# Window one-hots for the edge counts: key comparison moved to paired fp16 tensor_tensor operations, with the key pattern held in agg

A Trainium2 kernel in raw Bass, reviewed for correctness before it was run.

## The reference

~~~python
import numpy as np
import jax
import jax.numpy as jnp
def _softmax(x, axis=-1):
    return jax.nn.softmax(x, axis=axis)
def _gelu(x):
    return jax.nn.gelu(x, approximate=True)
def _silu(x):
    return jax.nn.silu(x)
def _sigmoid(x):
    return jax.nn.sigmoid(x)
def _layernorm(x, axis=-1, eps=1e-05):
    m = jnp.mean(x, axis=axis, keepdims=True)
    v = jnp.var(x, axis=axis, keepdims=True)
    return (x - m) / jnp.sqrt(v + eps)
def _scatter_add(tgt, idx, src, axis=0):
    return tgt.at[idx].add(src)
def _segment_sum(src, seg, n):
    return jax.ops.segment_sum(src, seg, n)
kernel_name = 'mk_gnn_resnorm_d4_gnn_r32_14f152'
def setup_inputs(seed: int=0):
    np.random.seed(seed)
    _w = jnp.asarray
    def _rec_inputs():
        import jax
        import jax.numpy as jnp
        _gk = jax.random.key(seed)
        x = -0.0001006 + 1 * jax.random.normal(jax.random.fold_in(_gk, 1), (3125, 96), jnp.float32)
        _s = jax.random.randint(jax.random.fold_in(_gk, 2), (50000,), 0, 3125, jnp.int32)
        _d = jax.random.randint(jax.random.fold_in(_gk, 3), (50000,), 0, 3125, jnp.int32)
        _loop = jnp.arange(3125, dtype=jnp.int32)
        src = jnp.concatenate([_s, _d, _loop])
        dst = jnp.concatenate([_d, _s, _loop])
        _o = jnp.argsort(dst, stable=True)
        src = src[_o]
        dst = dst[_o]
        edge_attr_96 = 5.93493e-05 + 1.00006 * jax.random.normal(jax.random.fold_in(_gk, 12), (103125, 96), jnp.float32)
        return (x, src, dst, edge_attr_96)
    x, src, dst, edge_attr_96 = _rec_inputs()
    def _L0_gnn_setup():
        import jax, jax.numpy as jnp
        import numpy as np
        N_NODES = 50000
        N_EDGES = 25000
        D = 96
        key = jax.random.key(seed)
        k_x, k_src, k_dst, k_ws, k_wn = jax.random.split(key, 5)
        x = jax.random.normal(k_x, (N_NODES, D), dtype=jnp.float32)
        src = jax.random.randint(k_src, (N_EDGES,), 0, N_NODES, dtype=jnp.int32)
        dst = jax.random.randint(k_dst, (N_EDGES,), 0, N_NODES, dtype=jnp.int32)
        W_self = jax.random.normal(k_ws, (D, D), dtype=jnp.float32) / np.sqrt(D)
        W_neigh = jax.random.normal(k_wn, (D, D), dtype=jnp.float32) / np.sqrt(D)
        b = jnp.zeros((D,), dtype=jnp.float32)
        return {'x': x, 'src': src, 'dst': dst, 'W_self': W_self, 'W_neigh': W_neigh, 'b': b}
    _L0_gnn_all = _L0_gnn_setup()
    _L0_gnn_in = {k: v for k, v in _L0_gnn_all.items() if k in ('W_self', 'W_neigh', 'b')}
    del _L0_gnn_all
    def _L1_gnn_setup():
        import jax, jax.numpy as jnp
        import numpy as np
        N_NODES = 50000
        N_EDGES = 25000
        IN_DIM = 96
        NUM_HEADS = 8
        HEAD_DIM = IN_DIM // NUM_HEADS
        key = jax.random.key(seed)
        ks = jax.random.split(key, 11)
        s = 1.0 / np.sqrt(IN_DIM)
        return {'x': jax.random.normal(ks[0], (N_NODES, IN_DIM), dtype=jnp.float32), 'edge_index': jax.random.randint(ks[1], (2, N_EDGES), 0, N_NODES, dtype=jnp.int64), 'edge_attr': jax.random.normal(ks[2], (N_EDGES, IN_DIM), dtype=jnp.float32), 'Wq': jax.random.normal(ks[3], (IN_DIM, IN_DIM), dtype=jnp.float32) * s, 'bq': jax.random.normal(ks[4], (IN_DIM,), dtype=jnp.float32) * s, 'Wk': jax.random.normal(ks[5], (IN_DIM, IN_DIM), dtype=jnp.float32) * s, 'bk': jax.random.normal(ks[6], (IN_DIM,), dtype=jnp.float32) * s, 'We': jax.random.normal(ks[7], (IN_DIM, IN_DIM), dtype=jnp.float32) * s, 'be': jax.random.normal(ks[8], (IN_DIM,), dtype=jnp.float32) * s, 'Wv': jax.random.normal(ks[9], (IN_DIM, IN_DIM), dtype=jnp.float32) * s, 'bv': jax.random.normal(ks[10], (IN_DIM,), dtype=jnp.float32) * s}
    _L1_gnn_all = _L1_gnn_setup()
    _L1_gnn_in = {k: v for k, v in _L1_gnn_all.items() if k in ('Wq', 'bq', 'Wk', 'bk', 'We', 'be', 'Wv', 'bv')}
    del _L1_gnn_all
    def _L2_gnn_setup():
        import jax, jax.numpy as jnp
        import numpy as np
        N_NODES = 50000
        N_EDGES = 25000
        IN_FEATS = 96
        OUT_FEATS = 96
        key = jax.random.key(seed)
        k1, k2, k3, k4, k5 = jax.random.split(key, 5)
        feat = jax.random.normal(k1, (N_NODES, IN_FEATS), dtype=jnp.float32)
        weight = jax.random.normal(k2, (IN_FEATS, OUT_FEATS), dtype=jnp.float32) * 0.05
        bias = jax.random.normal(k3, (OUT_FEATS,), dtype=jnp.float32) * 0.05
        src = jax.random.randint(k4, (N_EDGES,), 0, N_NODES, dtype=jnp.int64 if jax.config.jax_enable_x64 else jnp.int32)
        dst = jax.random.randint(k5, (N_EDGES,), 0, N_NODES, dtype=jnp.int64 if jax.config.jax_enable_x64 else jnp.int32)
        return {'feat': feat, 'weight': weight, 'bias': bias, 'src': src, 'dst': dst}
    _L2_gnn_all = _L2_gnn_setup()
    _L2_gnn_in = {k: v for k, v in _L2_gnn_all.items() if k in ('weight', 'bias')}
    del _L2_gnn_all
    def _L3_gnn_setup():
        import jax, jax.numpy as jnp
        import numpy as np
        N_NODES = 50000
        N_EDGES = 25000
        D_IN = 96
        D_OUT = 96
        key = jax.random.key(seed)
        k1, k2, k3, k4, k5, k6 = jax.random.split(key, 6)
        x = jax.random.normal(k1, (N_NODES, D_IN), dtype=jnp.float32)
        edge_index = jax.random.randint(k2, (2, N_EDGES), 0, N_NODES, dtype=jnp.int32)
        W_lin = jax.random.normal(k3, (D_OUT, D_IN), dtype=jnp.float32) * 0.1
        b_lin = jax.random.normal(k4, (D_OUT,), dtype=jnp.float32) * 0.1
        W_root = jax.random.normal(k5, (D_OUT, D_IN), dtype=jnp.float32) * 0.1
        b_root = jax.random.normal(k6, (D_OUT,), dtype=jnp.float32) * 0.1
        return {'x': x, 'edge_index': edge_index, 'W_lin': W_lin, 'b_lin': b_lin, 'W_root': W_root, 'b_root': b_root}
    _L3_gnn_all = _L3_gnn_setup()
    _L3_gnn_in = {k: v for k, v in _L3_gnn_all.items() if k in ('W_lin', 'b_lin', 'W_root', 'b_root')}
    del _L3_gnn_all
    return {'x': x, 'src': src, 'dst': dst, 'edge_attr_96': edge_attr_96, 'L0_gnn_W_self': _L0_gnn_in['W_self'], 'L0_gnn_W_neigh': _L0_gnn_in['W_neigh'], 'L0_gnn_b': _L0_gnn_in['b'], 'L1_gnn_Wq': _L1_gnn_in['Wq'], 'L1_gnn_bq': _L1_gnn_in['bq'], 'L1_gnn_Wk': _L1_gnn_in['Wk'], 'L1_gnn_bk': _L1_gnn_in['bk'], 'L1_gnn_We': _L1_gnn_in['We'], 'L1_gnn_be': _L1_gnn_in['be'], 'L1_gnn_Wv': _L1_gnn_in['Wv'], 'L1_gnn_bv': _L1_gnn_in['bv'], 'L2_gnn_weight': _L2_gnn_in['weight'], 'L2_gnn_bias': _L2_gnn_in['bias'], 'L3_gnn_W_lin': _L3_gnn_in['W_lin'], 'L3_gnn_b_lin': _L3_gnn_in['b_lin'], 'L3_gnn_W_root': _L3_gnn_in['W_root'], 'L3_gnn_b_root': _L3_gnn_in['b_root']}
def reference(x, src, dst, edge_attr_96, L0_gnn_W_self, L0_gnn_W_neigh, L0_gnn_b, L1_gnn_Wq, L1_gnn_bq, L1_gnn_Wk, L1_gnn_bk, L1_gnn_We, L1_gnn_be, L1_gnn_Wv, L1_gnn_bv, L2_gnn_weight, L2_gnn_bias, L3_gnn_W_lin, L3_gnn_b_lin, L3_gnn_W_root, L3_gnn_b_root):
    import jax
    import jax.numpy as jnp
    def _L0_gnn_ref(x, src, dst, W_self, W_neigh, b):
        import jax, jax.numpy as jnp
        import numpy as np
        N_NODES = 50000
        N_EDGES = 25000
        D = 96
        n = x.shape[0]
        msg = x[src]
        neigh_sum = jax.ops.segment_sum(msg, dst, num_segments=n)
        deg = jax.ops.segment_sum(jnp.ones(src.shape, x.dtype), dst, num_segments=n)
        h_neigh = neigh_sum / jnp.maximum(deg, 1.0)[:, None]
        return x @ W_self + h_neigh @ W_neigh + b
    def _L1_gnn_ref(x, edge_index, edge_attr, Wq, bq, Wk, bk, We, be, Wv, bv):
        import jax, jax.numpy as jnp
        import numpy as np
        N_NODES = 50000
        N_EDGES = 25000
        IN_DIM = 96
        NUM_HEADS = 8
        HEAD_DIM = IN_DIM // NUM_HEADS
        N = x.shape[0]
        H, D = (NUM_HEADS, HEAD_DIM)
        Q_h = (x @ Wq + bq).reshape(N, H, D)
        K_h = (x @ Wk + bk).reshape(N, H, D)
        V_h = (x @ Wv + bv).reshape(N, H, D)
        E = (edge_attr @ We + be).reshape(-1, H, D)
        src_idx = edge_index[0]
        dst_idx = edge_index[1]
        src = K_h[src_idx]
        dest = Q_h[dst_idx]
        score = src * dest / jnp.sqrt(jnp.asarray(D, x.dtype))
        score = score * E
        score = jnp.exp(jnp.clip(score.sum(-1, keepdims=True), -5.0, 5.0))
        msg = V_h[src_idx] * score
        wV = jax.ops.segment_sum(msg, dst_idx, num_segments=N)
        Z = jax.ops.segment_sum(score, dst_idx, num_segments=N)
        h_out = wV / (Z + 1e-06)
        return h_out.reshape(N, H * D)
    def _L2_gnn_ref(feat, weight, bias, src, dst):
        import jax, jax.numpy as jnp
        import numpy as np
        N_NODES = 50000
        N_EDGES = 25000
        IN_FEATS = 96
        OUT_FEATS = 96
        N = feat.shape[0]
        ones = jnp.ones(src.shape, dtype=feat.dtype)
        out_deg = jnp.clip(jax.ops.segment_sum(ones, src, num_segments=N), 1.0)
        in_deg = jnp.clip(jax.ops.segment_sum(ones, dst, num_segments=N), 1.0)
        feat_n = feat * (out_deg ** (-0.5))[:, None]
        agg = jax.ops.segment_sum(feat_n[src], dst, num_segments=N)
        rst = agg @ weight
        rst = rst * (in_deg ** (-0.5))[:, None]
        return rst + bias
    def _L3_gnn_ref(x, edge_index, W_lin, b_lin, W_root, b_root):
        import jax, jax.numpy as jnp
        import numpy as np
        N_NODES = 50000
        N_EDGES = 25000
        D_IN = 96
        D_OUT = 96
        src, dst = (edge_index[0], edge_index[1])
        n = x.shape[0]
        deg = jax.ops.segment_sum(jnp.ones(src.shape[0], dtype=x.dtype), dst, num_segments=n)
        dinv = jax.lax.rsqrt(jnp.maximum(deg, 1.0))
        norm = dinv[src] * dinv[dst]
        h = x @ W_lin.T + b_lin
        msgs = h[src] * norm[:, None]
        agg = jax.ops.segment_sum(msgs, dst, num_segments=n)
        out = agg + x @ W_root.T + b_root
        return jax.nn.relu(out)
    edge_index = jnp.stack([src, dst])
    x = _layernorm(x + _L0_gnn_ref(x, src, dst, L0_gnn_W_self, L0_gnn_W_neigh, L0_gnn_b), axis=-1)
    x = _layernorm(x + _L1_gnn_ref(x, edge_index, edge_attr_96, L1_gnn_Wq, L1_gnn_bq, L1_gnn_Wk, L1_gnn_bk, L1_gnn_We, L1_gnn_be, L1_gnn_Wv, L1_gnn_bv), axis=-1)
    x = _layernorm(x + _L2_gnn_ref(x, L2_gnn_weight, L2_gnn_bias, src, dst), axis=-1)
    x = _layernorm(x + _L3_gnn_ref(x, edge_index, L3_gnn_W_lin, L3_gnn_b_lin, L3_gnn_W_root, L3_gnn_b_root), axis=-1)
    return x
_drawn_inputs = setup_inputs
def setup_inputs(seed=0):
    import zlib
    import numpy as np
    out = dict(_drawn_inputs(seed))
    spreads = {'L0_gnn_b': (0.0, 0.1)}
    factors = {}
    for name, (base, spread) in spreads.items():
        noise = np.random.default_rng([zlib.crc32(name.encode()), seed]).standard_normal(out[name].shape)
        drawn = base * np.exp(spread * noise) if base else spread * noise
        out[name] = jnp.asarray(drawn.astype(out[name].dtype))
    for name, factor in factors.items():
        out[name] = (out[name] * factor).astype(out[name].dtype)
    return out
~~~

## The kernel before

This version passed the check below.

Parts that the change does not touch are left out, as marked.

~~~python
import concourse.bass as bass
from concourse import mybir
from contextlib import ExitStack
def residual_gnn_kernel(nc, x_in, src_in, dst_in, ea_in, w_self, w_neigh, w_kvq, w_edge, w_gcn, w_lin_root, out, n_nodes, n_edges):
    fp32, bf16, i32 = mybir.dt.float32, mybir.dt.bfloat16, mybir.dt.int32
    fp16, u8 = mybir.dt.float16, mybir.dt.uint8
    ALU, ACT, AX = mybir.AluOpType, mybir.ActivationFunctionType, mybir.AxisListType.X
    P = 128
    D = 96
    H = 8
    HD = D // H
    NB = x_in.shape[0] // P
    NR = NB * P
    NT = src_in.shape[1]
    G = 5
    CG = 6
    CT = G * CG
    C = NT // CT
    HT = CT // 2
    KV_RING = 6
    EA_RING = 3
    USED0 = KV_RING + 1
    LAG = 2
    QSCALE = float(HD) ** -0.5
    PAD_DST = 1 << 20
    LAST_BASE = NR - P
    PASSES_MAX = (n_nodes - 1) // P + 1
    NH = (n_nodes + P - 1) // P
    SW = 16
    BT = 3
    BC = NT // BT
    NP = NB // 2
    KV_PIECES = 4
    KEYS = NH * SW
    ACT_H = 15
    ctx = ExitStack()
    with ctx:
        def sb(name, shape, dt=fp32):
            return ctx.enter_context(nc.sbuf_tensor(name, shape, dt))
        def pb(name, shape, dt=fp32):
            return ctx.enter_context(nc.psum_tensor(name, shape, dt))
        def sem(name):
            return ctx.enter_context(nc.semaphore(name))
        kv_tab = nc.dram_tensor("kv_tab", [NR, 2 * D], fp32, kind="Internal").ap()
        q_tab = nc.dram_tensor("q_tab", [NR, 3 * D], bf16, kind="Internal").ap()
        t2_tab = nc.dram_tensor("t2_tab", [NR, D], fp32, kind="Internal").ap()
        t3_tab = nc.dram_tensor("t3_tab", [NR, D], fp32, kind="Internal").ap()
        WA = D + 1
        WT = D + H
        sums = {0: nc.dram_tensor("sum0", [NR, WA], fp32, kind="Internal").ap(),
                1: nc.dram_tensor("sum1", [NR, WT], fp32, kind="Internal").ap(),
                2: nc.dram_tensor("sum2", [NR, WA], fp32, kind="Internal").ap(),
                3: nc.dram_tensor("sum3", [NR, WA], fp32, kind="Internal").ap()}
        tables = {0: x_in, 2: t2_tab, 3: t3_tab}
        def rows(ap):
            return ap.rearrange("(b p) d -> p b d", p=P)
        ident = sb("ident", [P, P])
        ident_b = sb("ident_b", [P, P], bf16)
        iota_i = sb("iota_i", [P, P], i32)
        iota_f = sb("iota_f", [P, P])
        key_i = sb("key_i", [P, KEYS], i32)
        iota_h = sb("iota_h", [P, KEYS], fp16)
        ones = sb("ones", [P, P])
        iota_6 = sb("iota_6", [P, P, 2 * BT], bf16)
        lo_h = sb("lo_h", [P, NT], bf16)
        zero_b = sb("zero_b", [P, P], bf16)
        first_f = sb("first_f", [1, BC])
        first_i = sb("first_i", [1, BC + 2], i32)
        degsum = sb("degsum", [P, 1])
        bad_f = sb("bad_f", [1, 1])
        bad_i = sb("bad_i", [1, 1], i32)
        carry = sb("carry", [P, BC])
        carry_h = sb("carry_h", [P, BC], bf16)
        outpart = sb("outpart", [P, NH])
        src_all = sb("src_all", [P, NT], i32)
        dst_all = sb("dst_all", [P, NT], i32)
        dst_f = sb("dst_f", [P, NT])
        slot0 = sb("slot0", [P, NT])
        slot = sb("slot", [P, NT])
        key = slot
        cmin = sb("cmin", [P, 2 * C])
        cred = sb("cred", [C, 2])
        cwide = sb("cwide", [C, 2, P])
        base0 = sb("base0", [P, C])
        base_f = sb("base_f", [1, C])
        base_i = sb("base_i", [1, C + 1], i32)
        span_f = sb("span_f", [1, C])
        span_m = sb("span_m", [1, 1])
        span_i = sb("span_i", [1, 1], i32)
        xa = sb("xa", [P, NB, D])
        ya = sb("ya", [P, NB, D])
        agg = sb("agg", [P, NB, WT])
        stat = sb("stat", [P, 6, NB])
        outdeg = sb("outdeg", [P, NB])
        indeg = sb("indeg", [P, NB])
        dinv_out = sb("dinv_out", [P, NB])
        dinv_in = sb("dinv_in", [P, NB])
        parts = sb("parts", [P, NB, 3 * D + 2], bf16)
        MID, LOW, HIGH, ONE = 0, D, 2 * D, 3 * D
        counts = sb("counts", [P, NH, NH * P], u8)
        area = sb("area", [P, NB * 3 * D])
        kv_new = area[:, 0:NB * 2 * D].rearrange("p (b d) -> p b d", d=2 * D)
        at = 0
        def carve(n):
            nonlocal at
            at += n
            return area[:, at - n:at]
        kv = carve(KV_RING * G * 2 * D).rearrange("p (r g d) -> p r g d", r=KV_RING, g=G)
        rows_a = area[:, 0:KV_RING * G * WA].rearrange("p (r g d) -> p r g d", r=KV_RING, g=G)
        prod = carve(2 * G * D).rearrange("p (u n) -> p u n", u=2)
        oh = (agg[:, :, :].rearrange("p b d -> p (b d)")[:, 0:2 * G * P]
              .rearrange("p (u g n) -> p u g n", u=2, g=G))
        ea = (ya[:, :, :].rearrange("p b d -> p (b d)")[:, 0:EA_RING * G * P]
              .rearrange("p (r n) -> p r n", r=EA_RING))
        r3 = area[:, NH * P:][:, 0:NB * D].rearrange("p (b d) -> p b d", d=D)
        block_b = area[:, 0:NH * P].bitcast(bf16).rearrange("p (u h n) -> p u h n", u=2, h=NH)
        BR = 4
        key_oh = area[:, 0:BR * BT * KEYS // 2].bitcast(bf16).rearrange("p (u t n) -> p u t n", u=BR, t=BT)
        lo_oh = area[:, BR * BT * KEYS // 2:][:, 0:BR * BT * P].bitcast(bf16).rearrange("p (u n t) -> p u n t", u=BR, n=P)
        carry_oh = area[:, BR * BT * (KEYS // 2 + P):][:, 0:NH * BC // 2].bitcast(bf16).rearrange("p (h c) -> p h c", h=NH)
        w_self_t = sb("w_self_t", [D + 1, D])
        w_neigh_t = sb("w_neigh_t", [D, D])
        w_kvq_t = sb("w_kvq_t", [D + 1, 3 * D])
        w_edge_t = sb("w_edge_t", [D + 1, D])
        w_gcn_t = sb("w_gcn_t", [D + 1, D])
        w_lr_t = sb("w_lr_t", [D + 1, 2 * D])
        xs = sb("xs", [P, 2, 4, D])
        xT = sb("xT", [D + 1, 2, 4 * P])
        bn = sb("bn", [P, NB, 6])
        idx = sb("idx", [P, 2, HT], i32)
        oh_b = sb("oh_b", [P, 2, G, P], bf16)
        ohT = sb("ohT", [P, 2, G, P], bf16)
        q_land = sb("q_land", [P, 3 * D], bf16)
        q_win = sb("q_win", [P, 3 * D], bf16)
        sc = sb("sc", [P, 2, G * H])
        msg = sb("msg", [P, 2, G, WT])
        flush = sb("flush", [P, WT])
        lo_f = dst_f
        oh_hi = sb("oh_hi", [P, 2, G, NB], bf16)
        bank = [pb(f"bank{i}", [P, 512]) for i in range(8)]
        E_ps = [bank[0], bank[1]]
        Q_ps = [bank[2], bank[3]]
        T_ps = [bank[4][:, :].bitcast(bf16), bank[5][:, :].bitcast(bf16)]
        acc = bank[6]
        N_t = [bank[0], bank[1]]
        N_o = [bank[2], bank[3]]
        N_4 = [bank[2], bank[3], bank[6], bank[7]]
        N_2 = [bank[4], bank[5]]
        s_in_x, s_in_e, s_in_w, s_zeroed = sem("in_x"), sem("in_e"), sem("in_w"), sem("zeroed")
        s_zeros = sem("zeros_ready")
        s_pool = sem("pool_step")
# ... lines 152 to 155 left out
        s_deg_oh, s_deg_mm = sem("deg_onehot"), sem("deg_summed")
        b_clear, b_oh, b_mm, b_wr = (sem("counts_clear"), sem("window_onehot"), sem("window_summed"),
                                            sem("window_written"))
        d_go, d_cv, d_ca, d_mm, d_ea, d_st, d_ev = (sem("dense_parts"), sem("dense_block_dve"), sem("dense_block_act"),
# ... lines 160 to 178 left out
        L = {k: Agg(k) for k in range(4)}
        A = L[1]
# ... lines 181 to 192 left out
        NL = 18
# ... lines 194 to 196 left out
        SPLIT = 4
# ... lines 198 to 217 left out
        def _(sp):
            sp.dma_start(dst_all[:, :], dst_in).then_inc(s_in_e, 16)
            sp.dma_start(src_all[:, :], src_in).then_inc(s_in_e, 16)
            sp.dma_start(xa[:, :, :], rows(x_in)).then_inc(s_in_x, 16)
            for t, w in ((w_self_t, w_self), (w_neigh_t, w_neigh), (w_kvq_t, w_kvq), (w_edge_t, w_edge),
# ... lines 223 to 225 left out
            for k in range(4):
                w = sums[k].shape[1]
                sp.dma_start(sums[k].rearrange("(p b) d -> p (b d)", p=P),
                             agg[:, :, :].rearrange("p b d -> p (b d)")[:, 0:NB * w]).then_inc(s_zeroed, 16)
            npass = passes(sp)
            def aggregate(k):
# ... lines 232 to 238 left out
            def attention():
# ... lines 240 to 254 left out
                def load_rows(stored, c):
                    b = window(c)
                    if stored is not None:
                        sp.wait_ge(a.stored, stored * 16)
                    sp.dma_start(flush[:, 0:WT], sums[1][bass.ds(b, P), :]).then_inc(a.rows_ready, 16)
# ... lines 260 to 263 left out
                def chunk(it, c, first=False):
                    for g in range(CG):
# ... lines 266 to 268 left out
                        if g == 0:
                            load_window(it, c)
                            if first:
                                load_rows(None, 0)
                        if g == CG - 1 and not first:
                            store_rows(it, c - 1)
# ... lines 275 to 284 left out
            def load_sums(k, w):
                sp.wait_ge(sums_whole[k], 1)
                sp.dma_start(agg[:, :, 0:w], rows(sums[k])).then_inc(sums_loaded[k], 16)
            bad = load_bad(sp)
            with sp.If(bad):
# ... lines 290 to 304 left out
            for half in (slice(0, NP), slice(NP, NB)):
                sp.dma_start(agg[:, half, 0:WT], rows(sums[1])[:, half, :]).then_inc(sums_half[half.start // NP], 16)
            with sp.If(bad):
                sp.wait_ge(s_t2, 1)
# ... lines 309 to 328 left out
        def _(pool):
            nc.gpsimd.memset(ident[:, :], 0.0).then_inc(s_pool, 1)
            nc.gpsimd.iota(iota_i[:, :], [[1, P]], base=0, channel_multiplier=0).then_inc(s_pool, 1)
            nc.gpsimd.iota(key_i[:, :], [[1, KEYS]], base=0, channel_multiplier=0).then_inc(s_pool, 1)
            pool.wait_ge(s_pool, 1)
            nc.gpsimd.affine_select(out=ident[:, :], in_=ident[:, :], compare_op=ALU.not_equal, fill=1.0, base=0,
# ... lines 335 to 379 left out
            def attention():
                pool.wait_ge(s_kv_stored, 16 * KV_PIECES)
                with pool.Fori(0, npass) as p:
                    with pool.Fori(0, C) as c:
                        gathers(A, pool.snap(p * C + c), kv_tab, kv, 2 * D)
            pool.wait_ge(s_zeroed, 64)
            bad = load_bad(pool)
            with pool.If(bad):
# ... lines 388 to 394 left out
        def _(act):
            nc.scalar.preload_act_table(ACT.Sqrt)
            act.wait_ge(b_clear, 1)
            act.wait_ge(b_oh, 1)
            def write_window(c, u, first):
                act.wait_ge(b_mm, c + BR + 1)
                act.wait_ge(b_wr, c + BR)
                nc.scalar.copy(counts[:, :, bass.ds(first, SW)],
                               bank[u][:, 0:KEYS].rearrange("p (h n) -> p h n", n=SW)).then_inc(b_wr, 1)
            with act.Fori(0, BC // BR) as i:
                firsts = load_firsts(act, i * BR)
# ... lines 406 to 408 left out
            for w in range(BC % BR):
                write_window(BC // BR * BR + w, w, firsts[w])
            def dense(m, beside=None):
                def convert(b, u):
                    act.wait_ge(d_mm, b + (m * NH + 1))
# ... lines 414 to 438 left out
            npass = passes(act)
            def node(m, ins, out2=None):
                def stage(i, u):
                    act.wait_ge(n_tr, i + (m * NP + 1))
                    for k, src in enumerate(ins):
                        if src is agg and m == 0:
                            for q in range(2):
                                last = nc.scalar.activation(xs[:, u, 2 * k + q, :],
                                                            agg[:, bass.ds(i * 2 + q, 1), 0:D].rearrange("p o d -> p (o d)"),
                                                            ACT.Copy, scale=stat[:, 0, bass.ds(i * 2 + q, 1)])
                        else:
# ... lines 450 to 456 left out
                def evict(i, u):
                    if out2 is not None:
                        act.wait_ge(n_mm, i + (m * NP + 3))
                        w = out2.shape[2]
# ... lines 461 to 492 left out
            root(dinv_in[:, :])
            node(0, [xa, agg])
            normalise()
            act.wait_ge(n_go, 2)
            nc.scalar.copy(ea[D:D + 1, :, :].rearrange("p r n -> p (r n)"),
                           ones[D:D + 1, 0:1].broadcast_to([1, EA_RING * G * P])).then_inc(A.go, 1)
            node(1, [xa], kv_new)
            a = A
# ... lines 501 to 541 left out
            for b in range(NL, NB):
                last = nc.scalar.activation(agg[:, b, 0:D], ya[:, b, :], ACT.Identity, bias=stat[:, 5, b:b + 1],
                                            scale=stat[:, 4, b:b + 1])
            last.then_inc(s_split_act, 1)
            for part, step in ((HIGH, 1), (MID, 2)):
                for blocks, ready in ((slice(0, NL), step), (slice(NL, NB), step + 1)):
                    if part == HIGH and blocks.start:
                        act.wait_ge(s_split_act, 1)
                    else:
                        act.wait_ge(s_split, ready)
                    nc.scalar.copy(parts[:, blocks, part:part + D], agg[:, blocks, 0:D]).then_inc(s_split_act, 1)
            def norm(b):
                return nc.scalar.activation(xa[:, bass.ds(b, 1), :].rearrange("p o d -> p (o d)"),
# ... lines 555 to 558 left out
                    norm(b)
            with act.Else():
                dense(1, norm)
            norm(NH).then_inc(s_norm, 1)
            node(2, [agg])
            normalise()
            node(3, [xa], r3)
            with act.If(bad):
                act.nop()
            with act.Else():
                dense(2)
            normalise()
        @block.tensor
        def _(pe):
            pe.wait_ge(s_ident, 1)
            pe.wait_ge(s_prep, 4)
            for m in range(2):
                last = nc.tensor.transpose(bank[m][0:C, 0:P], cmin[:, m * C:(m + 1) * C], ident[:, :])
            last.then_inc(s_prep_pe, 1)
            pe.wait_ge(s_prep, 8)
            for m in range(2):
                last = nc.tensor.transpose(bank[2 + m][:, 0:C], cwide[:, m, :], ident[0:C, 0:C])
            last.then_inc(s_prep_pe, 1)
            pe.wait_ge(s_prep, 15)
            nc.tensor.matmul(bank[4][:, 0:BC], ones[0:1, :], first_f[0:1, :], start=True, stop=True).then_inc(s_prep_pe, 1)
            def window(c, w):
                bank_w = bank[w % BR][:, 0:KEYS]
                pe.wait_ge(b_oh, c + 1)
                pe.wait_ge(b_wr, c + 1)
                for t in range(BT):
                    nc.tensor.matmul(bank_w, lo_oh[:, w // 2, :, (w % 2) * BT + t], key_oh[:, w % BR, t, :],
                                     start=(t == 0), stop=False, skip_group_check=True)
                before = (w - 1) % (2 * BR)
                nc.tensor.matmul(bank_w.rearrange("p (h n) -> p h n", n=SW)[:, :, 0],
                                 lo_oh[:, before // 2, :, (before % 2) * BT + BT - 1],
                                 carry_oh[:, :, bass.ds(c, 1)].rearrange("p h o -> p (h o)"),
                                 start=False, stop=True, skip_group_check=True).then_inc(b_mm, 1)
            with pe.Fori(0, BC // (2 * BR)) as i:
                for w in range(2 * BR):
                    window(i * (2 * BR) + w, w)
            for w in range(BC % (2 * BR)):
                window(BC // (2 * BR) * (2 * BR) + w, w)
            def dense(m):
                if m == 0:
                    pe.wait_ge(s_pool_split, 5)
                pe.wait_ge(d_go, m + 1)
                def product(b, u):
                    n = b + m * NH
                    pe.wait_ge(d_ca, n + 1)
                    pe.wait_ge(d_cv, n + 1)
                    pe.wait_ge(d_ev, n + 1)
                    for h in range(NH):
                        last = nc.tensor.matmul(N_o[u][:, 0:ONE + 1], block_b[:, u, h, :], parts[:, h, 0:ONE + 1],
                                                start=(h == 0), stop=(h == NH - 1))
                    last.then_inc(d_mm, 1)
                with pe.Fori(0, NH // 2) as i:
                    for u in range(2):
                        product(i * 2 + u, u)
                product(NH - 1, 0)
            def out_degrees():
                pe.wait_ge(s_deg_oh, 1)
                nc.tensor.matmul(bank[7][:, 0:NB], zero_b[:, :], zero_b[:, 0:NB], start=True, stop=False,
                                 skip_group_check=True)
                with pe.Fori(0, NT // (2 * G)) as i:
                    for u in range(2):
                        pe.wait_ge(s_deg_oh, i * 2 + u + 2)
                        for j in range(G):
                            last = nc.tensor.matmul(bank[7][:, 0:NB], oh_b[:, u, j, :], oh_hi[:, u, j, :],
                                                    start=False, stop=False, skip_group_check=True)
                        last.then_inc(s_deg_mm, 1)
            npass = passes(pe)
            def aggregate(k):
                a = L[k]
                with pe.Fori(0, npass) as p:
                    with pe.Fori(0, C) as c:
                        it = pe.snap(p * C + c)
                        pe.wait_ge(a.flush_ready, p * (C + 1) + c + 1)
                        for g in range(CG):
# ... lines 637 to 639 left out
                            for j in range(G):
                                last = nc.tensor.matmul(acc[:, 0:WA], oh[:, g % 2, j, :], rows_a[:, r, j, 0:WA],
                                                        start=(g == 0 and j == 0), stop=(g == CG - 1 and j == G - 1))
                            last.then_inc(a.used, 1)
            def node(m, products):
                ins = 1 + max(k for terms in products for k, _, _ in terms)
                def transposes(i, u):
                    pe.wait_ge(n_staged, i + (m * NP + 1))
                    pe.wait_ge(n_xT, i + (m * NP + 1))
                    for k in range(2 * ins):
                        last = nc.tensor.transpose(N_t[u][0:D, k * P:(k + 1) * P], xs[:, u, k, :], ident[:, :])
                    last.then_inc(n_tr, 1)
                deep = len(products) == 2
                def product(i, u, slot):
# ... lines 654 to 659 left out
                    for terms, out_bank in zip(products, ((N_4 if deep else N_o)[slot], N_2[u])):
                        for q in range(2):
                            for j, (k, w, w_rows) in enumerate(terms):
                                n = w.shape[1]
                                last = nc.tensor.matmul(out_bank[:, q * n:(q + 1) * n],
                                                        xT[0:w_rows, u, (2 * k + q) * P:(2 * k + q + 1) * P], w,
                                                        start=(j == 0), stop=(j == len(terms) - 1))
# ... lines 667 to 676 left out
            pe.wait_ge(s_degsum, 1)
            nc.tensor.matmul(bank[4][0:1, 0:1], degsum[:, :], ones[:, 0:1], start=True, stop=True).then_inc(s_total, 1)
            bad = load_bad(pe)
            with pe.If(bad):
# ... lines 681 to 685 left out
            def segment(it, g, first=False):
# ... lines 687 to 691 left out
                for j in range(G):
                    last = nc.tensor.matmul(acc[:, 0:WT], oh[:, g % 2, j, :], msg[:, g % 2, j, :],
                                            start=(g == 0 and j == 0), stop=(g == CG - 1 and j == G - 1))
                last.then_inc(a.seg, 1)
            def products(it, g):
# ... lines 697 to 699 left out
                for j in range(G):
                    last = nc.tensor.transpose(T_ps[u][:, j * P:(j + 1) * P], oh_b[:, u, j, :], ident_b[:, :])
                last.then_inc(a.ohT_ps, 1)
                pe.wait_ge(a.ea_ready[g % EA_RING], (it * 2 + g // EA_RING + 1) * 16)
                pe.wait_ge(a.t1, n + 1)
                for j in range(G):
                    last = nc.tensor.matmul(E_ps[u][:, j * D:(j + 1) * D], ea[0:D + 1, g % EA_RING, j * P:(j + 1) * P],
                                            w_edge_t[:, :], start=True, stop=True)
                last.then_inc(a.e_done, 1)
# ... lines 709 to 712 left out
                for j in range(G):
                    for part in range(3):
                        last = nc.tensor.matmul(Q_ps[u][:, j * D:(j + 1) * D], ohT[:, u, j, :],
                                                q_win[:, part * D:(part + 1) * D],
                                                start=(part == 0), stop=(part == 2))
# ... lines 718 to 745 left out
        def _(dve):
# ... lines 747 to 753 left out
            V = nc.vector
            V.memset(agg[:, :, :], 0.0).then_inc(s_zeros, 1)
            for s_ in (n_tr, n_xT, n_mm, n_ev, n_ea):
                V.sem_inc(s_, 2)
# ... lines 758 to 761 left out
            V.sem_inc(b_wr, BR)
            V.sem_inc(b_mm, BR)
            for s_ in (d_mm, d_ev):
                V.sem_inc(s_, 2)
            for s_ in (A.oh32, A.ohT_ps, A.ohT_sb, A.q_done, A.t1, A.t2, A.seg):
                V.sem_inc(s_, 2)
            prep = Steps(s_prep)
            dve.wait_ge(s_in_e, 32)
            prep(V.tensor_copy(dst_f[:, :], dst_all[:, :]))
            prep(V.tensor_reduce(cmin[:, 0:C], dst_f[:, :].rearrange("p (c t) -> p c t", t=CT), AX, ALU.min))
            prep(V.scalar_tensor_tensor(out=slot0[:, :], in0=dst_f[:, :], scalar=float(PAD_DST), in1=dst_f[:, :],
                                        op0=ALU.is_lt, op1=ALU.mult))
            prep(V.tensor_reduce(cmin[:, C:2 * C], slot0[:, :].rearrange("p (c t) -> p c t", t=CT), AX, ALU.max))
            dve.wait_ge(s_prep_pe, 1)
            prep(V.tensor_reduce(cred[:, 0:1], bank[0][0:C, 0:P], AX, ALU.min))
            prep(V.tensor_reduce(cred[:, 1:2], bank[1][0:C, 0:P], AX, ALU.max))
            for m in range(2):
                prep(V.tensor_copy(cwide[:, m, :], cred[:, m:m + 1].broadcast_to([C, P])))
            dve.wait_ge(s_prep_pe, 2)
            prep(V.tensor_copy(base0[:, :], bank[2][:, 0:C]))
            prep(V.tensor_tensor(span_f[:, :], bank[3][0:1, 0:C], base0[0:1, :], ALU.subtract))
            prep(V.tensor_reduce(span_m[:, :], span_f[:, :], AX, ALU.max))
            prep(V.tensor_tensor(slot0[:, :].rearrange("p (c t) -> p c t", t=CT),
                                 dst_f[:, :].rearrange("p (c t) -> p c t", t=CT),
                                 base0[:, :].unsqueeze(2).broadcast_to([P, C, CT]), ALU.subtract))
            prep(V.memset(base_i[:, :], 0))
            V.tensor_copy(span_i[:, :], span_m[:, :]).then_inc(s_base, 1)
            prep(V.memset(ones[:, :], 1.0))
            prep(V.tensor_scalar(first_f[:, :], dst_f[0:1, :].rearrange("p (c t) -> p c t", t=BT)[:, :, 0], float(n_nodes),
                                 None, ALU.min))
            dve.wait_ge(s_ident, 1)
            prep(V.tensor_copy(ident_b[:, :], ident[:, :]))
            prep(V.tensor_copy(iota_f[:, :], iota_i[:, :]))
            prep(V.tensor_copy(iota_h[:, :], key_i[:, :]))
            prep(V.memset(zero_b[:, :], 0.0))
            prep(V.tensor_scalar(dst_all[:, :], src_all[:, :], P - 1, None, ALU.bitwise_and))
            prep(V.tensor_scalar(src_all[:, :], src_all[:, :], 7, None, ALU.logical_shift_right))
            prep(V.tensor_copy(lo_h[:, :], dst_all[:, :]))
            prep(V.tensor_copy(iota_6[:, :, :], iota_f[:, :].unsqueeze(2).broadcast_to([P, P, 2 * BT])))
            dve.wait_ge(s_prep_pe, 3)
            prep(V.memset(first_i[:, :], 0))
            prep(V.tensor_copy(first_i[:, 0:BC], first_f[:, :]))
            prep(V.tensor_tensor(key[:, :].rearrange("p (c t) -> p c t", t=BT),
                                 dst_f[:, :].rearrange("p (c t) -> p c t", t=BT),
                                 bank[4][:, 0:BC].unsqueeze(2).broadcast_to([P, BC, BT]), ALU.subtract))
            tile_before = dst_f[:, :].rearrange("p (c t) -> p c t", t=BT)[:, 0:BC - 1, BT - 1]
            prep(V.memset(carry[:, :], float(PAD_DST)))
            prep(V.tensor_tensor(carry[:, 1:BC], tile_before, bank[4][:, 1:BC], ALU.not_equal))
            prep(V.scalar_tensor_tensor(out=carry[:, 1:BC], in0=carry[:, 1:BC], scalar=float(PAD_DST),
                                        in1=src_all[:, :].rearrange("p (c t) -> p c t", t=BT)[:, 0:BC - 1, BT - 1],
                                        op0=ALU.mult, op1=ALU.add))
            prep(V.tensor_copy(carry_h[:, :], carry[:, :]))
            prep(V.tensor_scalar(dst_f[:, :], key[:, :], float(SW), float(PAD_DST), ALU.is_ge, ALU.mult))
            prep(V.tensor_tensor(dst_f[:, :], dst_f[:, :], key[:, :], ALU.add))
            prep(V.tensor_scalar(key[:, :], key[:, :], 0.0, float(PAD_DST), ALU.is_lt, ALU.mult))
            prep(V.tensor_tensor(dst_f[:, :], dst_f[:, :], key[:, :], ALU.add))
            prep(V.scalar_tensor_tensor(out=key[:, :], in0=src_all[:, :], scalar=float(SW), in1=dst_f[:, :],
                                        op0=ALU.mult, op1=ALU.add))
            def onehot(dst, width, vals, at):
                return V.tensor_tensor(dst, iota_f[:, 0:width].unsqueeze(1).broadcast_to([P, G, width]),
                                       vals[:, bass.ds(at, G)].unsqueeze(2).broadcast_to([P, G, width]), ALU.is_equal)
            def window_onehots(c, w):
                dve.wait_ge(b_mm, c + 1)
                if w % 2 == 0:
                    V.tensor_tensor(lo_oh[:, w // 2, :, :], iota_6[:, :, :],
                                    lo_h[:, bass.ds(c * BT, 2 * BT)].unsqueeze(1).broadcast_to([P, P, 2 * BT]), ALU.is_equal)
                for t in range(BT):
                    last = V.tensor_scalar(key_oh[:, w % BR, t, :], iota_h[:, :], key[:, bass.ds(c * BT + t, 1)], None,
                                           ALU.is_equal)
                last.then_inc(b_oh, 1)
            st = prep
            st(V.memset(lo_oh[:, BR - 1, :, :], 0.0))
            for h in range(NH):
                last = V.tensor_scalar(carry_oh[:, h, :], carry_h[:, :], float(h), None, ALU.is_equal)
            st(last)
            dve.wait_ge(b_clear, 1)
            with dve.Fori(0, BC // (2 * BR)) as i:
                for w in range(2 * BR):
                    window_onehots(i * (2 * BR) + w, w)
            for w in range(BC % (2 * BR)):
                window_onehots(BC // (2 * BR) * (2 * BR) + w, w)
            dve.wait_ge(b_wr, BC + BR)
            def dense(m, tail=None):
                def convert(b, u):
                    dve.wait_ge(d_mm, b + (m * NH + 1))
                    V.tensor_copy(block_b[:, u, ACT_H:NH, :], counts[:, ACT_H:NH, bass.ds(b * P, P)]).then_inc(d_cv, 1)
                def evict(b, u):
                    n = b + m * NH
                    row = agg[:, bass.ds(b, 1), 0:D].rearrange("p o d -> p (o d)")
                    dve.wait_ge(d_mm, n + 3)
                    dve.wait_ge(d_ea, n + 1)
                    scale = dinv_in[:, bass.ds(b, 1)] if m else 1.0
                    V.scalar_tensor_tensor(out=row, in0=N_o[u][:, MID:MID + D], scalar=scale, in1=row,
                                           op0=ALU.mult, op1=ALU.add).then_inc(d_st, 1)
                    dve.wait_ge(d_st, n + 1)
                    V.scalar_tensor_tensor(out=row, in0=N_o[u][:, LOW:LOW + D], scalar=scale, in1=row,
                                           op0=ALU.mult, op1=ALU.add).then_inc(d_ev, 1)
                def step(b, u, more=True):
                    evict(b, u)
                    if more:
# ... lines 862 to 874 left out
            def out_degrees():
                st = Steps(deg_step)
                st(V.tensor_copy(lo_f[:, :], dst_all[:, :]))
                st(V.tensor_scalar(slot[:, :], slot0[:, :], float(n_nodes), float(PAD_DST), ALU.is_ge, ALU.mult))
                st(V.tensor_tensor(slot[:, :], slot[:, :], src_all[:, :], ALU.add))
                V.sem_inc(s_deg_oh, 1)
                V.sem_inc(s_deg_mm, 2)
                with dve.Fori(0, NT // (2 * G)) as i:
                    for u in range(2):
                        dve.wait_ge(s_deg_mm, i * 2 + u + 1)
                        onehot(oh_b[:, u, :, :], P, lo_f, (i * 2 + u) * G)
                        onehot(oh_hi[:, u, :, :], NB, slot, (i * 2 + u) * G).then_inc(s_deg_oh, 1)
                dve.wait_ge(s_deg_mm, NT // G + 2)
                st(V.tensor_scalar(outdeg[:, :], bank[7][:, 0:NB], 1.0, None, ALU.max))
            npass = passes(dve)
            def start_pass_state(k):
# ... lines 891 to 895 left out
            def open_pass(k, p):
                a = L[k]
                st = Steps(a.step, p * 3 + 2 if k == 1 else p * 4 + 3)
                st(V.tensor_scalar(base_i[0:1, 1:C + 1], base_f[:, :], float(LAST_BASE), None, ALU.min))
                if k != 1:
                    st(V.memset(flush[:, :], 0.0))
                    V.sem_inc(a.flush_ready, 1)
                V.sem_inc(a.pass_ready, 1)
            def close_pass(k, p):
# ... lines 905 to 908 left out
                st = Steps(L[k].step, p * 3 + 3 if k == 1 else p * 4 + 5)
                st(V.tensor_scalar(slot[:, :], slot[:, :], float(-P), None, ALU.add))
                st(V.tensor_scalar(base_f[:, :], base_f[:, :], float(P), None, ALU.add))
            def copy_window(a, p, c, n, w):
                dve.wait_ge(a.flushed, (p * (C + 1) + c + 1) * 16)
# ... lines 914 to 935 left out
            def deviations(y):
# ... lines 937 to 944 left out
                st(V.tensor_tensor(stat[:, 0, :], even, odd, ALU.add))
                st(V.tensor_scalar(stat[:, 0, :], stat[:, 0, :], 0.5, None, ALU.mult))
                st(V.tensor_tensor(y[:, 0:NL, :], y[:, 0:NL, :], stat[:, 0, 0:NL].unsqueeze(2).broadcast_to([P, NL, D]),
                                   ALU.subtract))
                dve.wait_ge(s_sqrt, roots[0])
                st(V.reciprocal(stat[:, 3, :], stat[:, 2, :]))
                st(V.scalar_tensor_tensor(out=stat[:, 1, :], in0=stat[:, 0, :], scalar=-1.0, in1=stat[:, 3, :],
                                          op0=ALU.mult, op1=ALU.mult))
            def layer_norm(y, dst, dst_ready=None):
                deviations(y)
                V.sem_inc(s_norm_in, 1)
                ins = V.tensor_tensor(dst[:, 0:NL, :], y[:, 0:NL, :],
                                      stat[:, 3, 0:NL].unsqueeze(2).broadcast_to([P, NL, D]), ALU.mult)
                if dst_ready is not None:
                    ins.then_inc(dst_ready, 1)
                else:
# ... lines 961 to 1004 left out
            def scaled_edge_sums(k):
                aggregate(k)
                dve.wait_ge(sums_loaded[k], 16)
                V.tensor_tensor(agg[:, :, 0:D], agg[:, :, 0:D], wide(dinv_in[:, :]), ALU.mult).then_inc(s_scaled, 1)
                dve.wait_ge(s_scaled, k - 1)
            dve.wait_ge(s_zeroed, 64)
            st(V.memset(agg[:, NH:NB, :], 0.0))
            st(V.memset(parts[:, :, ONE:ONE + 1], 1.0))
            dense(0)
            V.reduce_sum(degsum[:, :], agg[:, :, D:WA].rearrange("p b o -> p (b o)"), AX).then_inc(s_degsum, 1)
            dve.wait_ge(s_total, 1)
            st(V.tensor_scalar(bad_f[:, :], bank[4][0:1, 0:1], float(n_edges), None, ALU.not_equal))
# ... lines 1017 to 1044 left out
            Q_STEPS = NP // 2 * SPLIT + 3
# ... lines 1046 to 1077 left out
            PIECES = 3
            SLICE = -(-n_nodes // (C * PIECES))
# ... lines 1080 to 1181 left out
            def residual3(b, n, dense_row=True):
                t = (n - 2 * NH) * 3
                row = blk(ya, b)
                if dense_row:
                    dve.wait_ge(d_ev, n + 3)
                V.tensor_tensor(row, blk(agg, b), blk(r3, b), ALU.add).then_inc(d_tail, 1)
                dve.wait_ge(d_tail, t + 1)
                V.scalar_tensor_tensor(out=row, in0=row, scalar=0.0, in1=blk(xa, b), op0=ALU.max,
# ... lines 1190 to 1200 left out
def kernel(x, src, dst, edge_attr_96, L0_gnn_W_self, L0_gnn_W_neigh, L0_gnn_b, L1_gnn_Wq, L1_gnn_bq, L1_gnn_Wk, L1_gnn_bk,
# ... lines 1202 to 1207 left out
    P, NR, NT, E, N = 128, 26 * 128, 810, 103125, 3125
    A = np.asarray
# ... lines 1210 to 1234 left out
    args = [nc.dram_tensor(n, list(a.shape), mb.dt.from_np(a.dtype), kind="ExternalInput").ap() for n, a in arrays.items()]
    out = nc.dram_tensor("out", [N, 96], mb.dt.float32, kind="ExternalOutput").ap()
# ... lines 1237 to 1240 left out
~~~

## The change

The count-building phase compares each edge's key, source block times 16 plus destination offset, with the 400 key positions of a window. The change replaces three per-tile `tensor_scalar` comparisons per window by one 16-bit `tensor_tensor` per pair of windows, in the same tile-innermost layout that `lo_oh` already uses. A replicated key pattern `key_6` is parked in `agg` once the zeroing DMAs have read it, and the edge keys are stored as fp16 in `key_h`. This cuts VectorE instruction count and semaphore traffic, and `b_oh` now advances by two per pair.

~~~diff
--- before.py
+++ after.py
@@ -58,9 +58,9 @@
         ident_b = sb("ident_b", [P, P], bf16)
         iota_i = sb("iota_i", [P, P], i32)
         iota_f = sb("iota_f", [P, P])
         key_i = sb("key_i", [P, KEYS], i32)
-        iota_h = sb("iota_h", [P, KEYS], fp16)
+        key_h = sb("key_h", [P, NT], fp16)
         ones = sb("ones", [P, P])
         iota_6 = sb("iota_6", [P, P, 2 * BT], bf16)
         lo_h = sb("lo_h", [P, NT], bf16)
         zero_b = sb("zero_b", [P, P], bf16)
@@ -114,11 +114,13 @@
               .rearrange("p (r n) -> p r n", r=EA_RING))
         r3 = area[:, NH * P:][:, 0:NB * D].rearrange("p (b d) -> p b d", d=D)
         block_b = area[:, 0:NH * P].bitcast(bf16).rearrange("p (u h n) -> p u h n", u=2, h=NH)
         BR = 4
-        key_oh = area[:, 0:BR * BT * KEYS // 2].bitcast(bf16).rearrange("p (u t n) -> p u t n", u=BR, t=BT)
-        lo_oh = area[:, BR * BT * KEYS // 2:][:, 0:BR * BT * P].bitcast(bf16).rearrange("p (u n t) -> p u n t", u=BR, n=P)
-        carry_oh = area[:, BR * BT * (KEYS // 2 + P):][:, 0:NH * BC // 2].bitcast(bf16).rearrange("p (h c) -> p h c", h=NH)
+        key_oh = area[:, 0:BR * BT * KEYS // 2].bitcast(fp16).rearrange("p (u n t) -> p u n t", u=BR // 2, n=KEYS)
+        key_6 = (agg[:, :, :].rearrange("p b d -> p (b d)")[:, 0:BT * KEYS].bitcast(fp16)
+                 .rearrange("p (n t) -> p n t", n=KEYS))
+        lo_oh = area[:, BR * BT * KEYS // 2:][:, 0:BR * BT * P].bitcast(fp16).rearrange("p (u n t) -> p u n t", u=BR, n=P)
+        carry_oh = area[:, BR * BT * (KEYS // 2 + P):][:, 0:NH * BC // 2].bitcast(fp16).rearrange("p (h c) -> p h c", h=NH)
         w_self_t = sb("w_self_t", [D + 1, D])
         w_neigh_t = sb("w_neigh_t", [D, D])
         w_kvq_t = sb("w_kvq_t", [D + 1, 3 * D])
         w_edge_t = sb("w_edge_t", [D + 1, D])
@@ -585,9 +587,10 @@
                 bank_w = bank[w % BR][:, 0:KEYS]
                 pe.wait_ge(b_oh, c + 1)
                 pe.wait_ge(b_wr, c + 1)
                 for t in range(BT):
-                    nc.tensor.matmul(bank_w, lo_oh[:, w // 2, :, (w % 2) * BT + t], key_oh[:, w % BR, t, :],
+                    nc.tensor.matmul(bank_w, lo_oh[:, w // 2, :, (w % 2) * BT + t],
+                                     key_oh[:, w // 2 % (BR // 2), :, (w % 2) * BT + t],
                                      start=(t == 0), stop=False, skip_group_check=True)
                 before = (w - 1) % (2 * BR)
                 nc.tensor.matmul(bank_w.rearrange("p (h n) -> p h n", n=SW)[:, :, 0],
                                  lo_oh[:, before // 2, :, (before % 2) * BT + BT - 1],
@@ -791,9 +794,10 @@
                                  None, ALU.min))
             dve.wait_ge(s_ident, 1)
             prep(V.tensor_copy(ident_b[:, :], ident[:, :]))
             prep(V.tensor_copy(iota_f[:, :], iota_i[:, :]))
-            prep(V.tensor_copy(iota_h[:, :], key_i[:, :]))
+            dve.wait_ge(s_zeroed, 64)
+            prep(V.tensor_copy(key_6[:, :, :], key_i[:, :].unsqueeze(2).broadcast_to([P, KEYS, 2 * BT])))
             prep(V.memset(zero_b[:, :], 0.0))
             prep(V.tensor_scalar(dst_all[:, :], src_all[:, :], P - 1, None, ALU.bitwise_and))
             prep(V.tensor_scalar(src_all[:, :], src_all[:, :], 7, None, ALU.logical_shift_right))
             prep(V.tensor_copy(lo_h[:, :], dst_all[:, :]))
@@ -814,22 +818,21 @@
             prep(V.tensor_scalar(dst_f[:, :], key[:, :], float(SW), float(PAD_DST), ALU.is_ge, ALU.mult))
             prep(V.tensor_tensor(dst_f[:, :], dst_f[:, :], key[:, :], ALU.add))
             prep(V.tensor_scalar(key[:, :], key[:, :], 0.0, float(PAD_DST), ALU.is_lt, ALU.mult))
             prep(V.tensor_tensor(dst_f[:, :], dst_f[:, :], key[:, :], ALU.add))
-            prep(V.scalar_tensor_tensor(out=key[:, :], in0=src_all[:, :], scalar=float(SW), in1=dst_f[:, :],
+            prep(V.scalar_tensor_tensor(out=key_h[:, :], in0=src_all[:, :], scalar=float(SW), in1=dst_f[:, :],
                                         op0=ALU.mult, op1=ALU.add))
             def onehot(dst, width, vals, at):
                 return V.tensor_tensor(dst, iota_f[:, 0:width].unsqueeze(1).broadcast_to([P, G, width]),
                                        vals[:, bass.ds(at, G)].unsqueeze(2).broadcast_to([P, G, width]), ALU.is_equal)
             def window_onehots(c, w):
-                dve.wait_ge(b_mm, c + 1)
                 if w % 2 == 0:
+                    dve.wait_ge(b_mm, c + 2)
                     V.tensor_tensor(lo_oh[:, w // 2, :, :], iota_6[:, :, :],
                                     lo_h[:, bass.ds(c * BT, 2 * BT)].unsqueeze(1).broadcast_to([P, P, 2 * BT]), ALU.is_equal)
-                for t in range(BT):
-                    last = V.tensor_scalar(key_oh[:, w % BR, t, :], iota_h[:, :], key[:, bass.ds(c * BT + t, 1)], None,
-                                           ALU.is_equal)
-                last.then_inc(b_oh, 1)
+                    V.tensor_tensor(key_oh[:, w // 2 % (BR // 2), :, :], key_6[:, :, :],
+                                    key_h[:, bass.ds(c * BT, 2 * BT)].unsqueeze(1).broadcast_to([P, KEYS, 2 * BT]),
+                                    ALU.is_equal).then_inc(b_oh, 2)
             st = prep
             st(V.memset(lo_oh[:, BR - 1, :, :], 0.0))
             for h in range(NH):
                 last = V.tensor_scalar(carry_oh[:, h, :], carry_h[:, :], float(h), None, ALU.is_equal)
~~~

## The check

The check is the build for the chip, then a run in the instruction-level simulator with its race detector on. The run must end, and the outputs must be finite and agree with the reference within bounds. The ways it can end:

A. it passes
B. a data race: two accesses to the same memory (SBUF, PSUM or DRAM) that nothing orders, a PSUM bank conflict among them
C. a semaphore race: a wait that different increments can meet, or an increment or clear that is not ordered with a wait and can change what the wait sees
D. deadlock or hang: instructions wait on each other for ever, whether the build finds the cycle, the simulator stops, or the run times out
E. NaN or inf turns up in an output or on the way
F. wrong values: finite, but they differ from the reference by more than the check allows
G. a read of memory that was never written or still holds another tile's data, or an access out of bounds
H. the build refuses the kernel: no space, an operand or instruction that the hardware rules do not allow, or a check of the builder such as low-precision accumulation
I. the chip stops the program with an error

## The review, before the run

Sizes used: NT=810, BT=3, BC=270, NH=25, KEYS=400, BR=4.

**Numerics of `key_h` (least trust).** `key_h` is fp16 and receives `src_all*SW + dst_f`.
- For an edge inside its window the value is at most 24·16+15 = 399, exact in fp16. `key_6` holds 0..399, also exact.
- For an edge outside the window, the preceding lines add `float(PAD_DST)` = 1048576 to `dst_f`. The old destination `key` was fp32 and held that easily. The largest finite fp16 value is 65504.
- Such entries always exist. 810·128 = 103680 slots carry 103125 edges, so 555 slots are padding. The code's own test `dst_f < PAD_DST` shows that padding carries PAD_DST.
- For padding, `key` = 1048576 − base with base at most 3125, so at least 1045451. `is_ge SW` adds another 1048576, giving about 2.09 million. The cast to fp16 gives inf.
- `is_equal` against a finite pattern then gives 0, so the counts stay right and no NaN follows. The infinity is nevertheless written to SBUF and read by `window_onehots`. A finiteness check on instruction results trips at this `scalar_tensor_tensor`, before any window is built.
- `carry_h` also holds PAD_DST, but it stays bf16, whose range suffices.

**`key_6` in `agg`.** It covers words 0..1199 of 2704.
- The four zeroing DMAs read `agg`; the new `dve.wait_ge(s_zeroed, 64)` waits for all of them. From the visible code they need only `s_zeros`, which DVE signals at its start, so no cycle appears.
- The next writer is the evict of `dense(0)`. It waits on `d_mm`, which depends on DVE's convert after every window one-hot.
- Rows NH.. start at word 2600 and are memset again. The rows below are read back only after ACT's evict (`d_ea`). That evict and Pool's split are not shown. A Pool scratch in `agg` would race, but DVE's unguarded memset of `agg` suggests there is none.

**`key_oh` ring.** Two buffers each hold a pair of windows: 2·400·6 = 4800 fp16, the same bytes as before.
- Pair c reuses the buffer of windows c−4 and c−3. `dve.wait_ge(b_mm, c + 2)` with the initial 4 means c−2 windows are finished, exactly through c−3. Safe.
- PE's index `w // 2 % (BR // 2)` matches DVE's.

**`lo_oh` ring.** Four pair buffers. The last reader of a buffer is the carry product of window c−6, finished under the same wait. Safe.

**`b_oh`.** It gains 2 per even window: 135 pairs give 270. PE waits for c+1, so both windows of a pair are covered. The increment sits on the later `key_oh` write, so `lo_oh` is covered too. ACT's wait for 1 is met at 2. An increment of 2 on a compute instruction is new among the visible lines and carries a small build risk.

**Deadlock.** Pair c needs only windows through c−3, whose one-hots were issued earlier. `b_wr` and the PSUM bank rotation are unchanged. Safe.

**Tail.** 270 mod 8 = 6, an even count. The last pair starts at c=268 and reads `key_h` columns 804..809. In bounds.

**`s_prep` counts.** One step replaces one step, and PE's waits for 4, 8 and 15 come earlier. Unchanged.

**Operands.** Both matmul operands are fp16 and accumulate in fp32 PSUM. The 0/1 one-hots are exact. The stride of six elements is the one `lo_oh` already used.

**Space.** `key_h` adds 820 bytes over `iota_h`. The listed tensors come to about 211 KB per partition with padding, against about 212,800 bytes usable (the Trainium skill's SBUF page gives about 208 KiB). Tight, but it fits.

Chances: A 27%, B 4%, C 1%, D 1%, E 59%, F 2%, G 1%, H 5%, I 0%.

Forecast: E.

## The result

The version produced NaN or inf.

~~~text
NonfiniteError: key_h has 222000 nonfinite elements, 72.265625%
~~~

## The repair

A later version passed the same check. Against the failing version:

~~~diff
--- before.py
+++ after.py
@@ -26,18 +26,19 @@
     LAST_BASE = NR - P
     PASSES_MAX = (n_nodes - 1) // P + 1
     NH = (n_nodes + P - 1) // P
     SW = 16
     BT = 3
     BC = NT // BT
     NP = NB // 2
     KV_PIECES = 4
     KEYS = NH * SW
+    OUTSIDE = 8192.0
     ACT_H = 15
     ctx = ExitStack()
     with ctx:
         def sb(name, shape, dt=fp32):
             return ctx.enter_context(nc.sbuf_tensor(name, shape, dt))
         def pb(name, shape, dt=fp32):
             return ctx.enter_context(nc.psum_tensor(name, shape, dt))
         def sem(name):
             return ctx.enter_context(nc.semaphore(name))
@@ -803,27 +804,28 @@
             prep(V.tensor_copy(lo_h[:, :], dst_all[:, :]))
             prep(V.tensor_copy(iota_6[:, :, :], iota_f[:, :].unsqueeze(2).broadcast_to([P, P, 2 * BT])))
             dve.wait_ge(s_prep_pe, 3)
             prep(V.memset(first_i[:, :], 0))
             prep(V.tensor_copy(first_i[:, 0:BC], first_f[:, :]))
             prep(V.tensor_tensor(key[:, :].rearrange("p (c t) -> p c t", t=BT),
                                  dst_f[:, :].rearrange("p (c t) -> p c t", t=BT),
                                  bank[4][:, 0:BC].unsqueeze(2).broadcast_to([P, BC, BT]), ALU.subtract))
             tile_before = dst_f[:, :].rearrange("p (c t) -> p c t", t=BT)[:, 0:BC - 1, BT - 1]
-            prep(V.memset(carry[:, :], float(PAD_DST)))
+            prep(V.memset(carry[:, :], OUTSIDE))
             prep(V.tensor_tensor(carry[:, 1:BC], tile_before, bank[4][:, 1:BC], ALU.not_equal))
-            prep(V.scalar_tensor_tensor(out=carry[:, 1:BC], in0=carry[:, 1:BC], scalar=float(PAD_DST),
+            prep(V.scalar_tensor_tensor(out=carry[:, 1:BC], in0=carry[:, 1:BC], scalar=OUTSIDE,
                                         in1=src_all[:, :].rearrange("p (c t) -> p c t", t=BT)[:, 0:BC - 1, BT - 1],
                                         op0=ALU.mult, op1=ALU.add))
             prep(V.tensor_copy(carry_h[:, :], carry[:, :]))
-            prep(V.tensor_scalar(dst_f[:, :], key[:, :], float(SW), float(PAD_DST), ALU.is_ge, ALU.mult))
+            prep(V.tensor_scalar(key[:, :], key[:, :], float(SW), None, ALU.min))
+            prep(V.tensor_scalar(dst_f[:, :], key[:, :], float(SW), OUTSIDE, ALU.is_ge, ALU.mult))
             prep(V.tensor_tensor(dst_f[:, :], dst_f[:, :], key[:, :], ALU.add))
-            prep(V.tensor_scalar(key[:, :], key[:, :], 0.0, float(PAD_DST), ALU.is_lt, ALU.mult))
+            prep(V.tensor_scalar(key[:, :], key[:, :], 0.0, OUTSIDE, ALU.is_lt, ALU.mult))
             prep(V.tensor_tensor(dst_f[:, :], dst_f[:, :], key[:, :], ALU.add))
             prep(V.scalar_tensor_tensor(out=key_h[:, :], in0=src_all[:, :], scalar=float(SW), in1=dst_f[:, :],
                                         op0=ALU.mult, op1=ALU.add))
             def onehot(dst, width, vals, at):
                 return V.tensor_tensor(dst, iota_f[:, 0:width].unsqueeze(1).broadcast_to([P, G, width]),
                                        vals[:, bass.ds(at, G)].unsqueeze(2).broadcast_to([P, G, width]), ALU.is_equal)
             def window_onehots(c, w):
                 if w % 2 == 0:
                     dve.wait_ge(b_mm, c + 2)
~~~

## Which parts matter

Each of these was run through the same check:

- only the part of the repair at lines 35 to 35 (from `ACT_H = 15`) of the failing version: produced NaN or inf, as before
- the repair without its part at lines 812 to 814 (from `prep(V.memset(carry[:, :], float(PAD_DST)))`) of the failing version: passed the check
- the repair without its part at lines 818 to 820 (from `prep(V.tensor_scalar(dst_f[:, :], key[:, :], float(SW), float(PAD_DST)`) of the failing version: produced NaN or inf, as before

## Why

**The fault.** The change declares `key_h = sb("key_h", [P, NT], fp16)` and makes it the destination of

`prep(V.scalar_tensor_tensor(out=key_h[:, :], in0=src_all[:, :], scalar=float(SW), in1=dst_f[:, :],`

The lines above it still mark an edge outside its window by adding `float(PAD_DST)`, which is 1 << 20 = 1048576. That suited the old fp32 `key`. The largest finite fp16 value is 65504.

**The arithmetic.** A padding slot carries destination PAD_DST. The window base is at most 3125 (`ALU.min` with `n_nodes`), so `key` is at least 1045451. `ALU.is_ge, ALU.mult` gives another 1048576, and their sum is at least 2094027. Stored as fp16 this becomes inf. Edges inside the window give at most 24·16 + 15 = 399, which is exact.

**The tool's count.** `key_h` itself has 128·810 = 103680 elements, fewer than the 222000 reported. The percentage gives a total of 222000 / 0.72265625 = 307200 = 128·400·6. That is the broadcast view `[P, KEYS, 2 * BT]` read by the `key_oh` comparison in `window_onehots`. Each stored value appears 400 times in it, so 222000 / 400 = 555 of 768 stored values are non-finite.

The number of padding slots is also 103680 − 103125 = 555. They fit the last pair of windows. The main loop covers 33·8 = 264 windows, and the tail's w = 4 is c = 268, which reads columns 804 to 809. Those hold 768 slots, and the last 555 slots in column order all lie there. The host layout is among the lines left out, so this placement is inferred from the exact match.

If the check stops at the first bad read, the earlier pairs held no inf. Then no real edge fell outside its window on these inputs. The output does not prove this.

**The repair.** The part that decides is the group on `key` and `dst_f`. Without it the check fails as before. It clamps with `prep(V.tensor_scalar(key[:, :], key[:, :], float(SW), None, ALU.min))` and adds OUTSIDE = 8192.0 in place of PAD_DST. A padding slot now gives 16 + 8192 plus 16 times its source block. For source blocks up to 24 that is at most 8592.

By arithmetic both changes on the `is_ge` path are needed. Without the clamp, `key` alone exceeds a million. Without OUTSIDE, 1048576 is still added. The `is_lt` line matters only for negative keys. These lines were not run apart from one another.

This is a cure of the range error. Every sentinel stays finite and far above 399: a negative key of at least −3125 plus 8192 is at least 5067, and fp16 rounding there moves it by a few units.

The `carry` lines play no part: the repair without them passed. `carry_h` is bf16, whose range holds 1048576. The definition `OUTSIDE = 8192.0` alone changes nothing, as its run shows.

**Not settled.** No run shows whether the failing version's counts would have been right had the simulator gone on.

## On a chip

Probably only the checker objects: by the code, an inf compared for equality with the finite pattern 0 to 399 gives 0, which is the wanted result, and a conversion that saturated at 65504 would give the same. Nothing shown states how the chip converts an overflowing fp32 result to fp16, and no chip run is shown.

## The review in hindsight

The review was right in letter and cause. The deciding step was to carry the sentinel through the narrowed destination: "The cast to fp16 gives inf", together with the count of 555 padding slots that are always present.

One step was wrong: "A finiteness check on instruction results trips at this `scalar_tensor_tensor`, before any window is built." The reported 222000 elements exceed the 103680 of `key_h`. They match the broadcast operand of the `key_oh` comparison, so the report came at a read, and by the match with 555 at the last pair of windows. The review assumed where the checker looks; nothing in the code could have shown it.

## What to carry to other kernels

When a change narrows the dtype of a tile, carry every sentinel and padding value through the arithmetic to the store, not only the values that matter. A sentinel of 1 << 20 fits fp32 and bf16 but not fp16, and this check rejects an inf in an operand even where the comparison would discard it. Clamp the unbounded term as well as shrinking the sentinel, and check that the marked value, after rounding, still equals no valid one. Use the element count in a non-finite report to find which access view it describes: here it pointed to a broadcast read, not to the store.
